# A change to a kernel

A Trainium2 kernel in raw Bass. Each change is traced through the code before it is run; then its result is given, and at the end why.

## The inputs

From the reference program:

~~~python
kernel_name = 'mk_seq_postln_d1_jaxref_r4_a4c088'
~~~

The reference program's inputs, by name, type and shape:

~~~text
L0_attn_hidden_states: float32 [2, 2048, 256]
L0_attn_w_qkv: float32 [1024, 256]
L0_attn_w_gated: float32 [512, 256]
L0_attn_w_proj: float32 [256, 512]
L0_attn_decay: float32 [8]
L0_ffn_w_gate: float32 [704, 256]
L0_ffn_w_up: float32 [704, 256]
L0_ffn_w_down: float32 [256, 704]
~~~

## The kernel

This version passes the check below. Parts that the changes do not touch are left out, as marked.

~~~python
from contextlib import ExitStack
import numpy as np
import concourse.bass as bass
from concourse import mybir
from concourse.alu_op_type import AluOpType as ALU
F32 = mybir.dt.float32
BF16 = mybir.dt.bfloat16
F32R = mybir.dt.float32r
U32 = mybir.dt.uint32
I32 = mybir.dt.int32
ACT = mybir.ActivationFunctionType
AX = mybir.AxisListType
P = 128
BATCH, SEQ, DM = 2, 2048, 256
QK, VD, HEADS = 256, 512, 8
DQ, DV = QK // HEADS, VD // HEADS
FF = 704
BLOCK = 16
KC = DM // P
CHUNKS = SEQ // P
TILES = BATCH * CHUNKS
PAIRS = QK // 2
GROUPS = 2
PER = HEADS // GROUPS
WIN = 2 * QK + 2 * VD
BANK = 512
GU = 2 * FF
GU_TILES = GU // P
VC = VD // P
FC = -(-FF // P)
F_AT = [min(P * c, FF - P) for c in range(FC)]
F_OLD = FC * P - FF
# ... lines 33 to 39 left out
H_STEPS = 4
# ... lines 41 to 48 left out
LOOP_FROM, LOOP_TO = 4, TILES // 2 - 1
PIECES = LOOP_TO - LOOP_FROM
W4 = GU_TILES * DM + KC * FF
PIECE = W4 // PIECES
assert PIECE * PIECES == W4 and PIECE % BLOCK == 0
NORMS = HEADS + 1
ZEROED = 4
WARM = 5
LAG = 3
NORM_STEPS = 8
QUAD = 4
# ... lines 60 to 65 stand in the diff
            return ctx.enter_context(nc.sbuf_tensor(name, shape, dt))
        def psum(name, shape):
            return ctx.enter_context(nc.psum_tensor(name, shape, F32))
# ... lines 69 to 81 stand in the diff
        w4 = sb("w4", [P, W4])
        wgu_hi = sb("wgu_hi", [P, KC, GU], F32R)
        wgu_lo = sb("wgu_lo", [P, KC, GU], F32R)
        powers = sb("powers", [HEADS + 1, POW_PITCH])
        dcol = sb("dcol", [HEADS, 1])
        dq = sb("dq", [P, GROUPS, P])
        shared = sb("shared", [P, 7 * HEADS * P])
        def views(buffer, *shapes):
            parts, at = [], 0
            for shape in shapes:
# ... lines 92 to 94 left out
                flat = buffer[:, at:at + size]
                parts.append(flat if len(shape) == 1 else flat.rearrange(f"p ({' '.join(axes)}) -> p {' '.join(axes)}", **dims))
# ... lines 97 to 103 stand in the diff
        xt = sb("xt", [P, 2, DM])
        tab = sb("tab", [P, 2, 2, PAIRS])
        qk_cos = sb("qk_cos", [P, 2, 2, PAIRS])
        qkT = sb("qkT", [P, 2 * GROUPS, P])
        qdT = sb("qdT", [P, GROUPS, P])
        kd = sb("kd", [P, QK])
        state = sb("state", [P, 2, GROUPS, DV])
        v_mean = sb("v_mean", [P, KC * HEADS])
        stats = sb("stats", [P, 6])
        moments = sb("moments", [P, 2, 1 + NORMS])
        var, root, rsq, fine, poly, rstd = (sb(k, [P, 2, NORMS]) for k in ("var", "root", "rsq", "fine", "poly", "rstd"))
        shift = sb("shift", [P, 2, 1])
        squares = sb("squares", [P, VD])
        opened = sb("opened", [P, 2, VD])
# ... lines 118 to 121 left out
        resid = sb("resid", [P, 2, DM])
        x1 = sb("x1", [P, TILES, DM])
        def quantiser(name, cols, bufs, **given):
            return {"amax": sb(name + "_amax", [P, cols // BLOCK]), "inv": sb(name + "_inv", [P, cols // BLOCK]),
                    "scale": sb(name + "_scale", [P, bufs, cols // BLOCK]),
                    **{k: given[k] if k in given else sb(name + "_" + k, [P, bufs, cols]) for k in ("unit", "rounder")},
                    "step": sem(name + "_step"), "rounder_ready": sem(name + "_rounder_ready"),
                    "rounded": sem(name + "_rounded"), "ready": sem(name + "_ready")}
# ... lines 130 to 134 left out
        silu, h, hq, _, h_unit, h_packed = views(
            shared, (FF,), (FF,), (2, FF), (to_state - 4 * FF,), (2, FF), (2, FF))
        h_steps, h_size = (h_packed[:, k].bitcast(BF16).rearrange("p (b k) -> p b k", k=FF) for k in range(2))
        (hT_hi, wdown_hi), (hT_lo, wdown_lo) = (
            views(w[:].rearrange("p c n -> p (c n)"), (2, FC * P), (FC, DM)) for w in (win_hi, win_lo))
        h_fp4 = quantiser("h", FF, 2, unit=h_unit, rounder=h_size)
# ... lines 141 to 146 left out
        quad = {k: sb(k + "2", [P, QUAD]) for k in ("var", "root", "rsq", "fine", "poly", "rstd", "shift")}
        ld_const, ld_proj, ld_w4, ld_decay = (sem(s) for s in ("ld_const", "ld_proj", "ld_w4", "ld_decay"))
# ... lines 149 to 154 left out
        stored = [sem("stored0"), sem("stored1")]
# ... lines 156 to 164 left out
        scores_done, ret_ready = sem("scores_done"), sem("ret_ready")
        qd_ready, kd_ready = sem("qd_ready"), sem("kd_ready")
        out_done, upd_done = sem("out_done"), sem("upd_done")
        state_summed, state_placed = sem("state_summed"), sem("state_placed")
        squared, opened_ready, heads_summed, resid_stats_done, resid_summed = (
            sem(s) for s in ("squared", "opened_ready", "heads_summed", "resid_stats_done", "resid_summed"))
        joint_step = sem("joint_step")
        rstd_ready, joint_ready, gated_ready = sem("rstd_ready"), sem("joint_ready"), sem("gated_ready")
        gated_turned, gatedT_ready, gatedT_lo_ready, y_done = (sem(s) for s in ("gated_turned", "gatedT_ready", "gatedT_lo_ready", "y_done"))
        wproj_hi_ready, wproj_lo_ready = sem("wproj_hi_ready"), sem("wproj_lo_ready")
        resid_done, x1_ready = sem("resid_done"), sem("x1_ready")
        w_turned, w_hi_ready, w_lo_ready = sem("w_turned"), sem("w_hi_ready"), sem("w_lo_ready")
        xT_done, xq_hi_ready, xq_lo_ready = sem("xT_done"), sem("xq_hi_ready"), sem("xq_lo_ready")
        gu_done = [sem(f"gu{j}_done") for j in range(3)]
        silu_done = [sem("silu0_done"), sem("silu1_done")]
# ... lines 180 to 185 stand in the diff
        xt_dram = x_tok.rearrange("b (c p) k -> c b p k", p=P)
        xf_dram = x_feat.rearrange("b (k p) (c t) -> c b p k t", p=P, t=P)
        tab_dram = tables.rearrange("(c p) f w j -> c p f w j", p=P)
        out_dram = out.rearrange("b (c p) k -> c b p k", p=P)
        w4_gu = w4[:, 0:GU_TILES * DM].rearrange("p (r k) -> p r k", k=DM)
        w4_down = w4[:, GU_TILES * DM:W4].rearrange("p (r k) -> p r k", k=FF)
        raw, wproj = views(x1[:].rearrange("p t k -> p (t k)"), (KC, WIN), (VC, DM))
        GU_COLS = [(BANK * j, min(BANK, GU - BANK * j)) for j in range(3)]
        G1 = FF - BANK
        U1 = BANK - G1
        GU_GROUPS = [(c, r, min(4, GU_TILES - r)) for c in range(KC) for r in range(0, GU_TILES, 4)]
        W_GROUPS = len(GU_GROUPS) + FC // 2
# ... lines 198 to 203 stand in the diff
        spread = lambda t: t.unsqueeze(2).to_broadcast([P, t.shape[1], BLOCK])
        def need(eng, s, value):
            if not (isinstance(value, int) and value <= 0):
                eng.wait_ge(s, value)
        def both_loops(eng, body, ffn_body, finish):
            first, last = 2 * LOOP_FROM, 2 * LOOP_TO
            for n in range(-2, first):
                body(n, n % 2, None)
            with eng.Fori(LOOP_FROM, LOOP_TO) as i:
# ... lines 213 to 218 left out
            for n in range(TILES + 5):
                finish(n)
                ffn_body(n, n % QUAD)
        def valid(n):
            return not isinstance(n, int) or 0 <= n < TILES
        def in_turn(n):
# ... lines 225 to 232 stand in the diff
            return [t for t in (n - 5, n - 4) if valid(t)]
        def columns(t, n):
            if not isinstance(n, int):
# ... lines 236 to 238 left out
        def width(n):
            return DM * len(tiles_of(n))
# ... lines 241 to 244 left out
        def _(sp):
# ... lines 246 to 257 left out
            sp.dma_start(dcol[:], decay.rearrange("(h a) -> h a", a=1)).then_inc(ld_decay, 16)
# ... lines 259 to 261 left out
            sp.dma_start(ident[:], eye).then_inc(ld_const, 16)
            sp.wait_ge(pow_step, POW_STEPS)
            sp.dma_start(pow_rows, powers[:]).then_inc(pow_saved, 16)
            sp.wait_ge(pow_saved, 16)
            sp.dma_start(flip, bass.AP(tensor=pow_dram.tensor, offset=1, ap=[[1, P], [POW_PITCH, HEADS + 1], [1, P]])).then_inc(ld_flip, 16)
            for j in range(PER):
                src = bass.AP(tensor=pow_dram.tensor, offset=j * POW_PITCH + P + 1,
                             ap=[[0, DQ], [PER * POW_PITCH, GROUPS], [1, P]])
# ... lines 270 to 276 stand in the diff
            def load_chunk(c):
                load_xf(c + 1, 0)
# ... lines 279 to 283 left out
            with sp.Fori(2, CHUNKS - 1) as c:
                load_chunk(c)
            for c in (CHUNKS - 2, CHUNKS - 1):
                for b in range(2):
                    load_xt(c, b)
# ... lines 289 to 297 stand in the diff
        def _(act):
            for j in (1, 0, 2):
                cols = slice(BANK * j, BANK * (j + 1))
                act.dma_start(raw[:, :, cols], w_in.rearrange("(c p) n -> p c n", p=P)[:, :, cols]).then_inc(ld_win[j], 16)
            def split_x(n, b):
                act.wait_ge(ld_xf[b], loads(n, b))
                need(act, g_done, n - 1)
                act.activation(x_hi[:, b], xf[:, b], ACT.Copy).then_inc(x_hi_ready, 1)
# ... lines 306 to 320 left out
            def copy_qkT(n):
# ... lines 322 to 324 left out
                act.activation(qkT[:].rearrange("p c t -> p (c t)"), turn[:], ACT.Copy).then_inc(qkT_ready, 1)
            def copy_v(n, b):
                act.wait_ge(v_done, n + 1)
                need(act, out_done, n - 1)
                act.activation(vs[:, b], proj[:, 1], ACT.Copy).then_inc(v_copied, 1)
            def open_gate(n, b):
                act.wait_ge(g_done, n + 1)
                need(act, opened_ready, n - 1)
                act.activation(gate[:, b], proj[:, 2], ACT.Silu).then_inc(gate_ready, 1)
# ... lines 334 to 340 stand in the diff
                need(act, gated_turned, n - 1)
                for k in range(HEADS):
                    cols = slice(DV * k, DV * (k + 1))
                    last = act.activation(gated[:, b, cols], opened[:, b, cols], ACT.Copy, scale=rstd[:, b, 1 + k:2 + k])
                last.then_inc(gated_ready, 1)
            def norm_x1(n):
                act.wait_ge(joint_ready, n)
                for row, t in enumerate((n - 5, n - 4)):
                    if valid(t):
                        act.activation(x1[:, t], resid[:, 1 - row], ACT.Identity, bias=shift[:, row], scale=rstd[:, row, 0:1]).then_inc(x1_ready, 1)
            def place_state(n, b):
                act.wait_ge(state_summed, n + 1)
# ... lines 353 to 359 stand in the diff
                    copy_qkT(n)
                if valid(n):
                    open_gate(n, b)
                if valid(n + 2) and not (isinstance(n, int) and n < 0):
                    split_x(n + 2, b)
                if in_turn(n - LAG):
                    copy_gatedT(n - LAG)
# ... lines 367 to 370 left out
                if carried(n - 1):
# ... lines 372 to 374 left out
                if b == 1 and tiles_of(n - 1):
                    round_x_from(n - 1)
# ... lines 377 to 383 stand in the diff
                for group in weights(n, 1):
                    turn_weights(group)
# ... lines 386 to 390 left out
            act.activation(squares[:, 0:1], moments[:, 0, 0:1], ACT.Silu)
# ... lines 392 to 411 left out
            def split_xq(n, b):
                act.wait_ge(xT_done, n + 1)
                need(act, gu_done[2], n - 1)
                need(act, xq_lo_ready, n)
                act.activation(xq_hi[:, b].rearrange("p c t -> p (c t)"), turn[:, 0:DM], ACT.Copy).then_inc(xq_hi_ready, 1)
# ... lines 417 to 421 left out
            def split_h(n, b):
                act.wait_ge(hT_done, n + 1)
                need(act, z_done, n - 1)
                act.activation(hT_hi[:, b], turned_h, ACT.Copy).then_inc(hT_hi_ready, 1)
            def norm_out(n, slot, ready):
                act.wait_ge(quad_ready, ready)
                act.activation(x1[:, n], x1[:, n], ACT.Identity, bias=quad["shift"][:, slot:slot + 1], scale=quad["rstd"][:, slot:slot + 1]).then_inc(out_ready, 1)
            def ffn_body(n, k):
# ... lines 430 to 432 left out
                if valid(n + 1):
                    split_xq(n + 1, 1 - b)
                if valid(n - 3):
                    split_h(n - 3, 1 - b)
                if valid(n):
                    open_ffn(n, 1)
                if valid(n - 1):
                    size_h(n - 1, 1 - b)
# ... lines 441 to 457 stand in the diff
                if n < 2:
                    normalise_heads(TILES - 2 + n, n)
                if n == 0:
                    norm_x1(TILES)
                elif n == 2:
                    round_x_from(TILES)
                elif n == 4:
# ... lines 465 to 471 left out
        def _(dve):
# ... lines 473 to 505 left out
            def decay_q(n):
                dve.wait_ge(qkT_ready, n + 1)
                if isinstance(n, int) and n == 0:
                    dve.wait_ge(ld_dq, 16 * PER)
                need(dve, out_done, n)
                dve.tensor_tensor(qdT[:].rearrange("p g t -> p (g t)"), turn[:, 0:GROUPS * P],
                                  dq[:].rearrange("p g t -> p (g t)"), ALU.mult).then_inc(qd_ready, 1)
            def decay_scores(n):
                dve.wait_ge(scores_done, n + 1)
                if isinstance(n, int) and n == 0:
                    dve.wait_ge(mask_ready, 1)
                need(dve, out_done, n)
                dve.tensor_tensor(ret[:].rearrange("p (j g) t -> p j (g t)", g=GROUPS), row_scores,
                                  dmask[:].rearrange("p (j g) t -> p j (g t)", g=GROUPS), ALU.mult).then_inc(ret_ready, 1)
            def add_resid(n, b):
# ... lines 521 to 527 stand in the diff
            def apply_gate(n, b):
# ... lines 529 to 535 stand in the diff
                dve.wait_ge(squared, n + 1)
                dve.tensor_reduce(moments[:, b, 2:2 + HEADS], head_cols(squares[:]), AX.X, ALU.add).then_inc(heads_summed, 1)
# ... lines 538 to 542 left out
            def sum_state(n, b):
                dve.wait_ge(upd_done, n + 1)
                need(dve, state_placed, n - 1)
                need(dve, state_summed, n)
                for g in range(GROUPS):
                    last = dve.scalar_tensor_tensor(state[:, b, g], state[:, b, g], dq[:, g, P - 1:P], upd[:, g], ALU.mult, ALU.add)
# ... lines 549 to 570 left out
            def joint_fine(n):
                dve.wait_ge(joint_step, joint_done(n) + 4)
                dve.scalar_tensor_tensor(columns_of(n, fine[:]), columns_of(n, rsq[:]), ROOT_C, columns_of(n, root[:]),
                                         ALU.add, ALU.mult).then_inc(joint_step, 1)
            def joint_fine_square(n):
                dve.wait_ge(joint_step, joint_done(n) + 5)
                z = columns_of(n, fine[:])
                dve.tensor_tensor(columns_of(n, rsq[:]), z, z, ALU.mult).then_inc(joint_step, 1)
# ... lines 579 to 605 left out
                dve.tensor_scalar(x_fp4["inv"][:, at], x_fp4["amax"][:, at], TIE_DOWN / FP4_MAX, SCALE_MIN * TIE_DOWN,
                                  ALU.mult, ALU.max).then_inc(x_fp4["step"], 1)
# ... lines 608 to 627 left out
                dve.tensor_scalar(w_fp4["scale"][:, 0], w_fp4["amax"][:], 1.0 / FP4_MAX, SCALE_MIN, ALU.mult, ALU.max)
                dve.tensor_scalar(w_fp4["inv"][:], w_fp4["amax"][:], TIE_DOWN / FP4_MAX, SCALE_MIN * TIE_DOWN, ALU.mult, ALU.max).then_inc(
                    w_fp4["step"], 1)
# ... lines 631 to 645 left out
                dve.tensor_scalar(h_fp4["scale"][:, b], h_fp4["amax"][:], 1.0 / FP4_MAX, SCALE_MIN, ALU.mult, ALU.max)
                dve.tensor_scalar(h_fp4["inv"][:], h_fp4["amax"][:], -TIE_DOWN / FP4_MAX, -SCALE_MIN * TIE_DOWN,
                                  ALU.mult, ALU.min).then_inc(h_fp4["step"], 1)
            def h_inverse(n, b):
                dve.wait_ge(h_fp4["step"], H_STEPS * n + 2)
                dve.reciprocal(h_fp4["inv"][:], h_fp4["inv"][:]).then_inc(h_fp4["step"], 1)
            def h_shift(n, b):
                dve.wait_ge(h_fp4["rounder_ready"], n + 1)
                dve.scalar_tensor_tensor(h_unit[:, b], h_size[:, b], SIZE_FROM, h_unit[:, b], ALU.max, ALU.add).then_inc(h_shifted, 1)
            def h_round(n, b):
                need(dve, h_fp4["ready"], n - 1)
                dve.wait_ge(h_shifted, n + 1)
                dve.scalar_tensor_tensor(h_steps[:, b], h_size[:, b], SIZE_FROM, h_unit[:, b], ALU.max, ALU.subtract).then_inc(h_fp4["rounded"], 1)
            def body(n, b, piece):
                joint, x, w = b == 0 and valid(n - 2), b == 1 and bool(tiles_of(n - 1)), piece is not None
# ... lines 661 to 666 stand in the diff
                    w_scale(piece)
                if x:
# ... lines 669 to 693 stand in the diff
                    joint_shift(n)
                if x:
# ... lines 696 to 759 left out
            def split_h(n, b):
                dve.wait_ge(hT_hi_ready, n + 1)
                need(dve, z_done, n - 1)
                dve.tensor_tensor(hT_lo[:, b], turned_h, hT_hi[:, b].bitcast(F32), ALU.subtract).then_inc(hT_lo_ready, 1)
            def add_out(n, b):
                dve.wait_ge(z_done, n + 1)
                if isinstance(n, int) and n == 0:
                    dve.wait_ge(x1_ready, TILES - LAG)
                dve.tensor_tensor(x1[:, n], z_of(b), x1[:, n], ALU.add).then_inc(resid2_done, 1)
            def out_stats(n, slot):
                dve.wait_ge(resid2_done, n + 1)
                dve.bn_stats(stats2[:, slot], x1[:, n]).then_inc(stats2_done, 1)
            def quad_moments(last, slots):
                dve.wait_ge(stats2_done, last + 1)
                for slot in slots:
                    done = dve.bn_aggr(moments2[:, slot], stats2[:, slot])
                done.then_inc(quad_step, 3)
            def among(slots):
                return slice(slots[0], slots[-1] + 1)
            def quad_var(done, slots):
                at = among(slots)
                dve.wait_ge(quad_step, done + 3)
                dve.tensor_scalar(quad["var"][:, at], moments2[:, at, 1], EPS, None, ALU.add).then_inc(quad_step, 1)
            def quad_guess(done, slots):
                at = among(slots)
                dve.wait_ge(quad_step, done + 4)
                dve.tensor_scalar(quad["root"][:, at].bitcast(I32), quad["var"][:, at].bitcast(I32), -0.5, float(ROOT_GUESS),
                                  ALU.mult, ALU.add).then_inc(quad_step, 1)
            def quad_square(done, slots):
                at = among(slots)
                dve.wait_ge(quad_step, done + 5)
                dve.tensor_tensor(quad["rsq"][:, at], quad["root"][:, at], quad["root"][:, at], ALU.mult).then_inc(quad_step, 1)
            def quad_product(done, slots):
                at = among(slots)
                dve.wait_ge(quad_step, done + 6)
                dve.scalar_tensor_tensor(quad["rsq"][:, at], quad["rsq"][:, at], -ROOT_K, quad["var"][:, at], ALU.mult, ALU.mult).then_inc(quad_step, 1)
            def quad_fine(done, slots):
                at = among(slots)
                dve.wait_ge(quad_step, done + 7)
                dve.scalar_tensor_tensor(quad["fine"][:, at], quad["rsq"][:, at], ROOT_C, quad["root"][:, at], ALU.add, ALU.mult).then_inc(quad_step, 1)
            def quad_fine_square(done, slots):
                at = among(slots)
                dve.wait_ge(quad_step, done + 8)
                dve.tensor_tensor(quad["rsq"][:, at], quad["fine"][:, at], quad["fine"][:, at], ALU.mult).then_inc(quad_step, 1)
            def quad_fine_product(done, slots):
                at = among(slots)
                dve.wait_ge(quad_step, done + 9)
                dve.tensor_tensor(quad["rsq"][:, at], quad["rsq"][:, at], quad["var"][:, at], ALU.mult).then_inc(quad_step, 1)
            def quad_poly(done, slots):
                at = among(slots)
                dve.wait_ge(quad_step, done + 10)
                dve.scalar_tensor_tensor(quad["poly"][:, at], quad["rsq"][:, at], ROOT_1, quad["rsq"][:, at], ALU.add, ALU.mult).then_inc(quad_step, 1)
            def quad_root(done, slots, first):
                at = among(slots)
                dve.wait_ge(quad_step, done + 11)
                need(dve, out_ready, first)
                dve.scalar_tensor_tensor(quad["rstd"][:, at], quad["poly"][:, at], ROOT_2, quad["fine"][:, at], ALU.add, ALU.mult).then_inc(quad_step, 1)
            def quad_shift(done, slots):
                at = among(slots)
                dve.wait_ge(quad_step, done + 12)
                dve.scalar_tensor_tensor(quad["shift"][:, at], moments2[:, at, 0], -1.0, quad["rstd"][:, at], ALU.mult, ALU.mult).then_inc(
                    quad_ready, len(slots))
            def whole_chain(last, done, slots, first):
# ... lines 823 to 833 left out
            def split_xq(n, b):
                dve.wait_ge(xq_hi_ready, n + 1)
                dve.tensor_tensor(xq_lo[:, b].rearrange("p c t -> p (c t)"), turn[:, 0:DM],
                                  xq_hi[:, b].rearrange("p c t -> p (c t)").bitcast(F32), ALU.subtract).then_inc(xq_lo_ready, 1)
            def gate_up(n):
                for part in silu_done:
                    dve.wait_ge(part, n + 1)
                dve.wait_ge(gu_done[2], n + 1)
                need(dve, h_fp4["step"], H_STEPS * n)
                dve.tensor_tensor(h, fresh_up, silu, ALU.mult).then_inc(h_done, 1)
            def split_gated(n):
                dve.wait_ge(gatedT_ready, n + 1)
                need(dve, y_done, n)
                dve.tensor_tensor(gatedT_lo[:], turn[:], gatedT_hi[:].bitcast(F32), ALU.subtract).then_inc(gatedT_lo_ready, 1)
            def ffn_body(n, k):
# ... lines 849 to 909 stand in the diff
                joint_square(n)
                joint_product(n)
                joint_fine(n)
                joint_fine_square(n)
# ... lines 914 to 946 left out
        def _(pool):
            def decay_k(n, b):
                pool.wait_ge(rot_ready, n + 1)
                need(pool, upd_done, n)
                if isinstance(n, int) and n == 0:
                    pool.wait_ge(mask_ready, 1)
                weight = dmask[:, :, P - 1].rearrange("p (j g) -> p g j", g=GROUPS)
                for g in range(GROUPS):
                    last = pool.tensor_tensor(kd[:, P * g:P * (g + 1)].rearrange("p (j d) -> p j d", d=DQ),
# ... lines 956 to 963 stand in the diff
                pool.wait_ge(x_fp4["step"], FP4_STEPS // 2 * (n - 4) + FP4_STEPS)
            def round_x1(n):
                unit, rounder = (x_fp4[k][:, 0, 0:width(n)] for k in ("unit", "rounder"))
                pool.wait_ge(x_fp4["rounder_ready"], n - 2)
                pool.tensor_tensor(unit, unit, rounder, ALU.add).then_inc(x_fp4["rounded"], 2)
                pool.wait_ge(x_fp4["rounded"], n - 2)
                pool.tensor_tensor(columns(steps_flat, n), unit, rounder, ALU.subtract).then_inc(x_fp4["ready"], 2)
# ... lines 971 to 974 left out
            def round_w4(piece):
                unit, rounder = w_fp4["unit"][:, 0], w_fp4["rounder"][:, 0]
                pool.wait_ge(w_fp4["rounder_ready"], piece + 1)
                pool.tensor_tensor(unit, unit, rounder, ALU.add).then_inc(w_fp4["rounded"], 1)
                pool.wait_ge(w_fp4["rounded"], 2 * piece + 1)
                pool.tensor_tensor(unit, unit, rounder, ALU.subtract).then_inc(w_fp4["rounded"], 1)
                pool.wait_ge(w_fp4["rounded"], 2 * piece + 2)
                pool.tensor_tensor(over_blocks(w4[:, bass.ds(piece * PIECE, PIECE)]), over_blocks(unit), spread(w_fp4["scale"][:, 0]),
                                   ALU.mult).then_inc(w_fp4["ready"], 1)
            def body(n, b, piece):
# ... lines 985 to 992 stand in the diff
                    round_w4(piece)
                if b == 0 and tiles_of(n - 2):
                    behind_chain(n)
                    round_x1(n - 2)
            def split_win_gate():
                cols = slice(2 * BANK, WIN)
# ... lines 999 to 1003 left out
            def rescale_x(n, b):
                pool.wait_ge(x_fp4["ready"], n + 2 + b)
                need(pool, xT_done, n - 1)
                pool.tensor_tensor(over_blocks(xq[:, b]), over_blocks(x_steps[:, n]), spread(x_scales[:, n]), ALU.mult).then_inc(xq_ready, 1)
            def h_to_unit(n, b):
                pool.wait_ge(h_fp4["step"], H_STEPS * n + 3)
                need(pool, h_fp4["rounded"], n - 1)
                pool.tensor_tensor(over_blocks(h_unit[:, b]), over_blocks(h), spread(h_fp4["inv"][:]), ALU.mult).then_inc(h_fp4["step"], 1)
            def rescale_h(n, b):
                need(pool, hT_done, n - 1)
                pool.wait_ge(h_fp4["rounded"], n + 1)
# ... lines 1015 to 1025 stand in the diff
                    round_x1(TILES - 2)
                elif n == 2:
                    round_x1(TILES)
                elif n == 6:
# ... lines 1030 to 1033 left out
        def _(pe):
            def accumulate(dst, parts):
                for k, (lhs, rhs) in enumerate(parts):
                    last = pe.matmul(dst, lhs, rhs, start=k == 0, stop=k == len(parts) - 1)
                return last
# ... lines 1039 to 1057 left out
            def turn_qk(n, b):
# ... lines 1059 to 1061 left out
                need(pe, gatedT_lo_ready, n - LAG)
                for m in range(2 * GROUPS):
                    last = pe.transpose(turn[:, P * m:P * (m + 1)], rot[:, b, P * m:P * (m + 1)], ident[:])
                last.then_inc(turned, 1)
            def scores(n):
                if isinstance(n, int) and n == 0:
                    pe.wait_ge(mask_ready, 1)
                pe.wait_ge(qkT_ready, n + 1)
# ... lines 1070 to 1075 stand in the diff
                        last = pe.matmul(row_scores[:, j, P * g:P * (g + 1)], qkT[rows, GROUPS + g], qkT[rows, g], start=True, stop=True)
                last.then_inc(scores_done, 1)
            def cross(n, b):
                pe.wait_ge(qd_ready, n + 1)
# ... lines 1080 to 1104 stand in the diff
                    pe.wait_ge(xq_lo_ready, n - (TILES - LAG) + 1)
                else:
                    pe.wait_ge(qd_ready, n + LAG + 1)
                for c in range(VC):
                    last = pe.transpose(turn[:, P * c:P * (c + 1)], gated[:, b, P * c:P * (c + 1)], ident[:])
                last.then_inc(gated_turned, 1)
            def project_out(n):
                pe.wait_ge(gatedT_lo_ready, n + 1)
# ... lines 1113 to 1120 stand in the diff
                    turn_qk(n, b)
                if valid(n + 1):
# ... lines 1123 to 1125 left out
                if in_turn(n - LAG):
                    turn_gated(n - LAG, 1 - b)
                if carried(n):
# ... lines 1129 to 1147 left out
            def flip_mask():
                pe.wait_ge(ld_flip, 16)
                for g in range(GROUPS):
                    last = pe.matmul(score[:, g], flip[:, HEADS], flip[:, PER * g:PER * (g + 1)], start=True, stop=True)
# ... lines 1152 to 1158 stand in the diff
                    for left in (rot_ready, v_copied, gate_ready, ret_ready):
                        pe.wait_ge(left, TILES)
                need(pe, w_lo_ready, group - 2)
                if group < len(GU_GROUPS):
                    c, r, count = GU_GROUPS[group]
                    for m in range(count):
                        last = pe.transpose(proj[:, group % 3, P * m:P * (m + 1)], w4_gu[:, r + m, P * c:P * (c + 1)], ident[:])
                else:
                    c = 2 * (group - len(GU_GROUPS))
                    for m in range(2):
                        for r in range(KC):
                            last = pe.transpose(proj[:, group % 3, DM * m + P * r:DM * m + P * (r + 1)],
                                                w4_down[:, r, F_AT[c + m]:F_AT[c + m] + P], ident[:])
                last.then_inc(w_turned, 1)
            def gate_up(n, b, j):
                lo, width = GU_COLS[j]
                if j == 0:
                    pe.wait_ge(xq_lo_ready, n + 1)
                    if isinstance(n, int) and n == 0:
                        pe.wait_ge(w_lo_ready, W_GROUPS)
                need(pe, silu_done[0] if j == 0 else h_done, n)
                wide(proj[:, j, 0:width], xq_hi[:, b], xq_lo[:, b], wgu_hi, wgu_lo, slice(lo, lo + width)).then_inc(gu_done[j], 1)
            def turn_h(n, b):
                pe.wait_ge(h_fp4["ready"], n + 1)
                need(pe, hT_lo_ready, n)
                for c in range(FC):
                    last = pe.transpose(score[:, c // 4, P * (c % 4):P * (c % 4 + 1)], hq[:, b, F_AT[c]:F_AT[c] + P], ident[:])
                last.then_inc(hT_done, 1)
            def turn_xq(n, b):
# ... lines 1188 to 1191 left out
                for c in range(KC):
                    last = pe.transpose(turn[:, P * c:P * (c + 1)], xq[:, b, P * c:P * (c + 1)], ident[:])
# ... lines 1194 to 1226 left out
    scale = scale_vec[None, :] ** (pos[:, None].astype(np.float64) / 512.0)
    by = (scale * DQ ** -0.5, 1.0 / scale)
# ... lines 1229 to 1235 left out
    rows = [wqkv[o + e:o + QK:2] for o in (0, QK) for e in (0, 1)] + [wqkv[2 * QK:], np.asarray(L0_attn_w_gated)]
# ... lines 1237 to 1255 left out
~~~

## The check

Each version is built for the chip and then run in the instruction-level simulator with its race detector on. The run must end, and the outputs must be finite and agree with the reference within bounds. A version can fail by a data race, a semaphore race, a deadlock, NaN or inf, wrong values, a read of memory that it has not written, or a refusal by the build. The simulator fills memory that was never written with NaN and refuses most reads of bytes that still belong to an earlier tile.

## Change 1, to the kernel above

~~~diff
--- before.py
+++ after.py
@@ -60,6 +60,9 @@
 QUAD_STEPS = 12
 def slot(h):
     return 2 * (h % PER) + h // PER
+def place(h):
+    g, j = divmod(h, PER)
+    return PER * (j // 2) + 2 * g + j % 2
 def retention_ffn(nc, x_tok, x_feat, w_in, w_proj, w_gu, w_down, decay, tables, eye, pow_dram, out):
     with ExitStack() as ctx:
         def sb(name, shape, dt=F32):
@@ -69,13 +72,12 @@
         def sem(name):
             return ctx.enter_context(nc.semaphore(name))
         turn = psum("turn", [P, BANK])
-        wide_banks = psum("wide_banks", [P, 5, BANK])
+        wide_banks = psum("wide_banks", [P, 7, BANK])
         proj, score = wide_banks[:, 0:3], wide_banks[:, 3:5]
         row_scores = wide_banks[:, 1:5, 0:GROUPS * P]
-        mixed = psum("mixed", [P, BANK])
-        upd_y = psum("upd_y", [P, GROUPS * DV + DM])
-        upd = upd_y[:, 0:GROUPS * DV].rearrange("p (g v) -> p g v", v=DV)
-        y = upd_y[:, GROUPS * DV:]
+        mixed = wide_banks[:, 5:7, DM:BANK]
+        y = score[:, 1, DM:BANK]
+        upd = wide_banks[:, 6, 0:GROUPS * DV].rearrange("p (g v) -> p g v", v=DV)
         ident = sb("ident", [P, P])
         win_hi = sb("win_hi", [P, KC, WIN], F32R)
         win_lo = sb("win_lo", [P, KC, WIN], F32R)
@@ -97,7 +99,7 @@
                 at += size
             return parts
         rot, vs, gate, gated, state_bd, ret, dmask = views(
-            shared, (2, 2 * QK), (2, VD), (2, VD), (2, VD), (2, GROUPS, PER * DV), (HEADS, P), (HEADS, P))
+            shared, (2, 2 * QK), (2, VD), (2, VD), (2, VD), (2, GROUPS, 2 * DV), (HEADS, P), (HEADS, P))
         xf = sb("xf", [P, 2, KC, P])
         x_hi = sb("x_hi", [P, 2, KC, P], F32R)
         x_lo = sb("x_lo", [P, 2, KC, P], F32R)
@@ -180,6 +182,7 @@
         h_done = sem("h_done")
         hT_done, hT_hi_ready, hT_lo_ready, z_done = sem("hT_done"), sem("hT_hi_ready"), sem("hT_lo_ready"), sem("z_done")
         resid2_done, stats2_done, quad_step = sem("resid2_done"), sem("stats2_done"), sem("quad_step")
+        last_ready = sem("last_ready")
         quad_ready, out_ready, xq_ready = sem("quad_ready"), sem("out_ready"), sem("xq_ready")
         pow_rows = bass.AP(tensor=pow_dram.tensor, offset=0, ap=[[POW_PITCH, HEADS + 1], [1, POW_PITCH]])
         flip = wgu_lo[:, 0, 0:(HEADS + 1) * P].bitcast(F32).rearrange("p (h t) -> p h t", t=P)
@@ -198,6 +201,7 @@
         W_PARTS = [range(0, 3), range(3, 5), range(5, W_GROUPS)]
         flat = lambda t: t.rearrange("p g t -> p (g t)")
         turned_h, fresh_up = flat(score)[:, 0:FC * P], flat(proj[:, 1:3])[:, G1:G1 + FF]
+        halves = lambda t: t.rearrange("p (r c) -> p r c", r=2)
         head_cols = lambda t: t.rearrange("p (h v) -> p h v", v=DV)
         x1_flat, steps_flat, scales_flat = (t[:].rearrange("p t k -> p (t k)") for t in (x1, x_steps, x_scales))
         over_blocks = lambda t: t.rearrange("p (b e) -> p b e", e=BLOCK)
@@ -225,8 +229,10 @@
             return valid(n) and valid(n + LAG)
         def weights(n, part):
             return W_PARTS[part] if isinstance(n, int) and n == TILES - 1 else ()
+        def y_of(n):
+            return wide_banks[:, 6, 0:DM] if isinstance(n, int) and n >= TILES - LAG else y
         def z_of(b):
-            return (y if b else mixed[:, 0:DM])
+            return wide_banks[:, 5 + b, 0:DM]
         def carried(n):
             return valid(n) and valid(n + BATCH)
         def tiles_of(n):
@@ -270,7 +276,8 @@
                 sp.dma_start(dq[DQ * j:DQ * (j + 1)], src).then_inc(ld_dq, 16)
             load_xf(1, 0)
             load_xf(1, 1)
-            sp.dma_start(wproj[:], w_proj.rearrange("(c p) n -> p c n", p=P)).then_inc(ld_proj, 16)
+            for r in range(2):
+                sp.dma_start(wproj[:, 2 * r:2 * r + 2], w_proj.rearrange("(g r p) n -> r p g n", g=GROUPS, p=P)[r]).then_inc(ld_proj, 16)
             sp.dma_start(w4_gu, w_gu.rearrange("(r p) k -> p r k", p=P)).then_inc(ld_w4, 16)
             sp.dma_start(w4_down, w_down.rearrange("(r p) k -> p r k", p=P)).then_inc(ld_w4, 16)
             load_tab(1)
@@ -289,9 +296,12 @@
             def store(c, b):
                 sp.wait_ge(out_ready, 2 * c + b + 1)
                 sp.dma_start(out_dram[c, b], x1[:, 2 * c + b]).then_inc(stored[b], 16)
-            with sp.Fori(0, CHUNKS) as c:
+            with sp.Fori(0, CHUNKS - 1) as c:
                 for b in range(2):
                     store(c, b)
+            for b in range(2):
+                sp.wait_ge(last_ready, b + 1)
+                sp.dma_start(out_dram[CHUNKS - 1, b], x1[:, TILES - 2 + b]).then_inc(stored[b], 16)
             for b in range(2):
                 sp.wait_ge(stored[b], 16 * CHUNKS)
         @block.scalar
@@ -334,7 +344,7 @@
             def square_heads(n):
                 act.wait_ge(out_done, n + 1)
                 need(act, heads_summed, n)
-                act.activation(squares[:], mixed[:], ACT.Square, scale=DV ** -0.5).then_inc(squared, 1)
+                act.activation(halves(squares[:]), mixed, ACT.Square, scale=DV ** -0.5).then_inc(squared, 1)
             def normalise_heads(n, b):
                 act.wait_ge(rstd_ready, n + 2 - b)
                 act.wait_ge(opened_ready, n + 1)
@@ -353,7 +363,7 @@
                 act.wait_ge(out_done, n + 1)
                 for j in range(PER):
                     rows = slice(DQ * j, DQ * (j + 1))
-                    last = act.activation(state_bd[rows, b, :, DV * j:DV * (j + 1)], state[rows, b], ACT.Copy)
+                    last = act.activation(state_bd[rows, b, :, DV * (j % 2):DV * (j % 2 + 1)], state[rows, b], ACT.Copy)
                 last.then_inc(state_placed, 1)
             def body(n, b, piece):
                 if valid(n):
@@ -377,7 +387,7 @@
                 if valid(n + 1):
                     copy_v(n + 1, 1 - b)
                 if isinstance(n, int) and n == 0:
-                    act.wait_ge(ld_proj, 16)
+                    act.wait_ge(ld_proj, 32)
                     act.activation(wproj_hi[:], wproj, ACT.Copy).then_inc(wproj_hi_ready, 1)
                 if valid(n):
                     square_heads(n)
@@ -441,17 +451,18 @@
                 if k == 3 and valid(n - 11) and valid(n):
                     for slot in (0, 1):
                         norm_out(n - 11 + slot, slot, n - 7)
-                if k == 0 and valid(n - 12) and valid(n - 1):
+                if k == 0 and valid(n - 12) and valid(n):
                     for slot in (2, 3):
                         norm_out(n - 12 + slot, slot, n - 8)
-                if isinstance(n, int) and n == TILES + 1:
+                if n == TILES + 1:
+                    for slot in (2, 3):
+                        norm_out(TILES - 3 * QUAD + slot, slot, TILES - 2 * QUAD)
+                elif n == TILES + 2:
                     for slot in range(QUAD):
                         norm_out(TILES - 2 * QUAD + slot, slot, TILES - QUAD)
-                elif isinstance(n, int) and n == TILES + 2:
+                elif n == TILES + QUAD:
                     for slot in (0, 1):
-                        norm_out(TILES - QUAD + slot, slot, TILES - 2)
-                elif isinstance(n, int) and n >= TILES + 3:
-                    norm_out(n - 5, (n - 5) % QUAD, n - 4)
+                        norm_out(TILES - QUAD + slot, slot, TILES)
             def finish(n):
                 if n < LAG:
                     copy_gatedT(TILES - LAG + n)
@@ -521,7 +532,7 @@
                 dve.wait_ge(y_done, n + 1)
                 dve.wait_ge(ld_xt[b], loads(n, b))
                 need(dve, x1_ready, n - 1)
-                dve.tensor_tensor(resid[:, b], y, xt[:, b], ALU.add).then_inc(resid_done, 1)
+                dve.tensor_tensor(resid[:, b], y_of(n), xt[:, b], ALU.add).then_inc(resid_done, 1)
             def resid_stats(n, b):
                 dve.wait_ge(resid_done, n + 1)
                 dve.bn_stats(stats[:], resid[:, b]).then_inc(resid_stats_done, 1)
@@ -529,7 +540,8 @@
                 dve.wait_ge(squared, n + 1)
                 dve.wait_ge(gate_ready, n + 1)
                 need(dve, gated_ready, n - 1)
-                dve.tensor_tensor(opened[:, b], mixed[:], gate[:, b], ALU.mult).then_inc(opened_ready, 1)
+                dve.tensor_tensor(opened[:, b].rearrange("p (r g c) -> p r g c", r=2, g=GROUPS), mixed.rearrange("p r (g c) -> p r g c", g=GROUPS),
+                                  gate[:, b].rearrange("p (g r c) -> p r g c", g=GROUPS, r=2), ALU.mult).then_inc(opened_ready, 1)
             def sum_squares(n, b):
                 need(dve, resid_stats_done, n - LAG + 1)
                 need(dve, joint_ready, n - b)
@@ -661,6 +673,10 @@
                 if joint:
                     joint_var(n)
                     joint_guess(n)
+                if valid(n):
+                    decay_q(n)
+                if valid(n):
+                    decay_scores(n)
                 if x:
                     x_scale(n - 1)
                 if w and b == 1:
@@ -669,25 +685,22 @@
                     x_inverse(n - 1)
                 if w and b == 1:
                     w_inverse(piece)
-                if valid(n):
-                    decay_q(n)
                 if joint:
                     joint_square(n)
                     joint_product(n)
-                    joint_fine(n)
-                    joint_fine_square(n)
-                if valid(n):
-                    decay_scores(n)
                 if w and b == 1:
                     w_unit(piece)
                     w_exponent(piece)
                 if in_turn(n - LAG):
                     split_gated(n - LAG)
+                if joint:
+                    joint_fine(n)
                 for group in weights(n, 0):
                     turn_weights(group)
                 if carried(n):
                     sum_state(n, b)
                 if joint:
+                    joint_fine_square(n)
                     joint_fine_product(n)
                     joint_poly(n)
                     joint_root(n)
@@ -849,61 +862,102 @@
                 b = k % 2
                 slots = range(QUAD)
                 out, quant = valid(n - 5), valid(n - 1)
-                first = n - QUAD - (QUAD + k)
-                spread_chain = (not isinstance(n, int) or n < TILES) and valid(first)
+                first = n - 2 * QUAD - k
+                chain = valid(first) and n < TILES
                 done = QUAD_STEPS // QUAD * first
+                if n > TILES:
+                    return last_bodies(n, b, slots)
                 if out:
                     add_out(n - 5, 1 - b)
                 if quant:
                     dve.wait_ge(h_done, n)
                     h_max(n - 1)
                 if out:
-                    out_stats(n - 5, (k - 5) % QUAD)
+                    out_stats(n - 5, (n - 5) % QUAD)
                 if quant:
                     h_scale(n - 1, 1 - b)
-                if spread_chain and k == 0:
-                    quad_moments(n - 5, slots)
-                if quant:
-                    h_inverse(n - 1, 1 - b)
-                if spread_chain:
-                    if k == 1:
-                        quad_var(done, slots)
-                    elif k == 2:
-                        quad_fine(done, slots)
-                    elif k == 3:
-                        quad_root(done, slots, first)
-                if valid(n + 1):
-                    split_xq(n + 1, 1 - b)
-                if spread_chain:
-                    if k == 1:
-                        quad_guess(done, slots)
+                if chain:
+                    if k == 0:
+                        quad_moments(n - 5, slots)
+                    elif k == 1:
+                        quad_square(done, slots)
                     elif k == 2:
                         quad_fine_square(done, slots)
                     elif k == 3:
-                        quad_shift(done, slots)
+                        quad_root(done, slots, first)
+                if quant:
+                    h_inverse(n - 1, 1 - b)
+                if n == TILES:
+                    h_to_unit(n - 1, 1 - b)
+                if valid(n + 1):
+                    split_xq(n + 1, 1 - b)
                 if valid(n - 3):
                     split_h(n - 3, 1 - b)
-                if spread_chain:
-                    if k == 1:
-                        quad_square(done, slots)
+                if valid(n):
+                    gate_up(n)
+                if chain:
+                    if k == 0:
+                        quad_var(done, slots)
+                    elif k == 1:
+                        quad_product(done, slots)
                     elif k == 2:
                         quad_fine_product(done, slots)
-                if valid(n):
-                    gate_up(n)
-                if spread_chain:
-                    if k == 1:
-                        quad_product(done, slots)
+                    elif k == 3:
+                        quad_shift(done, slots)
+                if n == TILES:
+                    quad_moments(n - 5, slots)
+                    quad_var(done, slots)
+                    quad_guess(done, slots)
+                    quad_square(done, slots)
+                if quant:
+                    h_shift(n - 1, 1 - b)
+                if chain:
+                    if k == 0:
+                        quad_guess(done, slots)
+                    elif k == 1:
+                        quad_fine(done, slots)
                     elif k == 2:
                         quad_poly(done, slots)
                 if quant:
-                    h_shift(n - 1, 1 - b)
                     h_round(n - 1, 1 - b)
-                if isinstance(n, int) and n == TILES:
-                    whole_chain(TILES - 5, QUAD_STEPS * (TILES // QUAD - 2), slots, TILES - 2 * QUAD)
-                elif isinstance(n, int) and n == TILES + 2:
-                    whole_chain(TILES - 3, QUAD_STEPS * (TILES // QUAD - 1), range(0, 2), TILES - QUAD)
-                elif isinstance(n, int) and n >= TILES + 3:
-                    whole_chain(n - 5, QUAD_STEPS * (TILES // QUAD + n - TILES - 3), range((n - 5) % QUAD, (n - 5) % QUAD + 1), TILES - QUAD)
+                if n == TILES:
+                    rescale_h(n - 1, 1 - b)
+            def last_bodies(n, b, slots):
+                done = QUAD_STEPS * (TILES // QUAD - 2)
+                if n == TILES + 1:
+                    split_h(TILES - 2, 0)
+                    add_out(TILES - 4, 0)
+                    out_stats(TILES - 4, 0)
+                    quad_product(done, slots)
+                    quad_fine(done, slots)
+                    quad_fine_square(done, slots)
+                    quad_fine_product(done, slots)
+                elif n == TILES + 2:
+                    add_out(TILES - 3, 1)
+                    split_h(TILES - 1, 1)
+                    out_stats(TILES - 3, 1)
+                    quad_poly(done, slots)
+                    quad_root(done, slots, TILES - 2 * QUAD)
+                    quad_shift(done, slots)
+                else:
+                    add_out(n - 5, 1 - b)
+                    out_stats(n - 5, (n - 5) % QUAD)
+                if n == TILES + QUAD:
+                    whole_chain(TILES - 1, done + QUAD_STEPS, slots, TILES - QUAD)
+                    for t in (TILES - 2, TILES - 1):
+                        norm_last(t, t % QUAD)
+            def norm_last(n, slot):
+                dve.wait_ge(quad_ready, TILES)
+                dve.tensor_scalar(x1[:, n], x1[:, n], quad["rstd"][:, slot:slot + 1], quad["shift"][:, slot:slot + 1],
+                                  ALU.mult, ALU.add).then_inc(last_ready, 1)
+            def h_to_unit(n, b):
+                dve.wait_ge(h_fp4["step"], H_STEPS * n + 3)
+                dve.wait_ge(h_fp4["rounded"], n - 1)
+                dve.tensor_tensor(over_blocks(h_unit[:, b]), over_blocks(h), spread(h_fp4["inv"][:]), ALU.mult).then_inc(h_fp4["step"], 1)
+            def rescale_h(n, b):
+                dve.wait_ge(hT_done, n - 1)
+                dve.wait_ge(h_fp4["rounded"], n + 1)
+                dve.tensor_tensor(over_blocks(hq[:, b]), over_blocks(h_steps[:, b]), spread(h_fp4["scale"][:, b]), ALU.mult).then_inc(h_fp4["ready"], 1)
             def joint_chain(n):
                 joint_var(n)
                 joint_guess(n)
@@ -956,8 +1010,8 @@
                                               rot[:, b, QK + P * g:QK + P * (g + 1)].rearrange("p (j d) -> p j d", d=DQ),
                                               weight[:, g].unsqueeze(2).to_broadcast([P, PER, DQ]), ALU.mult)
                 last.then_inc(kd_ready, 1)
-            def behind_fine(n):
-                pool.wait_ge(joint_step, NORM_STEPS // 2 * (n - 2) + 6)
+            def behind_queries(n):
+                pool.wait_ge(qd_ready, n + 1)
             def behind_chain(n):
                 pool.wait_ge(joint_ready, n)
             def behind_x_exponent(n):
@@ -985,8 +1039,8 @@
                 if carried(n):
                     decay_k(n, b)
                 if valid(n + 2) and not (isinstance(n, int) and n < 0):
-                    if b == 0 and valid(n - 2):
-                        behind_fine(n)
+                    if valid(n - 2):
+                        behind_queries(n)
                     split_x(n + 2, b)
                 if piece is not None and b == 1:
                     behind_x_exponent(n - 1)
@@ -1015,11 +1069,11 @@
                 pool.tensor_tensor(over_blocks(hq[:, b]), over_blocks(h_steps[:, b]), spread(h_fp4["scale"][:, b]), ALU.mult).then_inc(h_fp4["ready"], 1)
             def ffn_body(n, k):
                 b = k % 2
-                if valid(n - 1):
+                if valid(n - 1) and n < TILES:
                     h_to_unit(n - 1, 1 - b)
                 if valid(n + 2):
                     rescale_x(n + 2, b)
-                if valid(n - 1):
+                if valid(n - 1) and n < TILES:
                     rescale_h(n - 1, 1 - b)
             def finish(n):
                 if n == 0:
@@ -1070,6 +1124,7 @@
                 pe.wait_ge(v_copied, n + 1)
                 pe.wait_ge(gate_ready, n + 1)
                 need(pe, ret_ready, n)
+                need(pe, resid_done, n - LAG)
                 for g in range(GROUPS):
                     for j in range(PER):
                         rows = slice(DQ * j, DQ * (j + 1))
@@ -1080,25 +1135,31 @@
                 need(pe, state_placed, n - 1)
                 need(pe, opened_ready, n)
                 for g in range(GROUPS):
-                    pe.matmul(mixed[:, PER * DV * g:PER * DV * (g + 1)], qdT[:, g], state_bd[:, b, g],
-                              start=g == 0, stop=False, skip_group_check=True)
+                    for r in range(2):
+                        rows = slice(2 * DQ * r, 2 * DQ * (r + 1))
+                        last = pe.matmul(mixed[:, r, 2 * DV * g:2 * DV * (g + 1)], qdT[rows, g], state_bd[rows, b, g],
+                                         start=g == 0, stop=False, skip_group_check=True)
+                if carried(n):
+                    last.then_inc(upd_done, 1)
             def mix(n, b):
                 pe.wait_ge(ret_ready, n + 1)
+                if carried(n):
+                    pe.wait_ge(state_summed, n + 1)
                 for k in range(HEADS):
-                    last = pe.matmul(mixed[:, DV * k:DV * (k + 1)], ret[:, slot(k)], vs[:, b, DV * k:DV * (k + 1)],
-                                     start=False, stop=k == HEADS - 1, skip_group_check=True)
+                    r, at = place(k) // PER, place(k) % PER
+                    last = pe.matmul(mixed[:, r, DV * at:DV * (at + 1)], ret[:, slot(k)], vs[:, b, DV * k:DV * (k + 1)],
+                                     start=False, stop=k >= HEADS - 2, skip_group_check=True)
                 last.then_inc(out_done, 1)
             def update(n, b):
                 pe.wait_ge(kd_ready, n + 1)
                 pe.wait_ge(v_copied, n + 1)
                 need(pe, state_summed, n)
-                need(pe, resid_done, n - LAG)
+                need(pe, opened_ready, n)
                 for g in range(GROUPS):
                     for j in range(PER):
                         k = PER * g + j
-                        last = pe.matmul(upd[DQ * j:DQ * (j + 1), g], kd[:, DQ * k:DQ * (k + 1)], vs[:, b, DV * k:DV * (k + 1)],
-                                         start=True, stop=True)
-                last.then_inc(upd_done, 1)
+                        pe.matmul(upd[DQ * j:DQ * (j + 1), g], kd[:, DQ * k:DQ * (k + 1)], vs[:, b, DV * k:DV * (k + 1)],
+                                  start=True, stop=True)
             def turn_gated(n, b):
                 pe.wait_ge(gated_ready, n + 1)
                 if isinstance(n, int) and n >= TILES - LAG:
@@ -1113,8 +1174,11 @@
                 if isinstance(n, int) and n == 0:
                     pe.wait_ge(wproj_lo_ready, 1)
                 need(pe, resid_done, n)
-                pe.wait_ge(state_summed, n + LAG + 1 if not isinstance(n, int) else min(n + LAG + 1, TILES - BATCH))
-                accumulate(y, [(t[:, P * c:P * (c + 1)], w[:, c]) for t, w in
+                if isinstance(n, int) and n >= TILES - LAG:
+                    pe.wait_ge(opened_ready, TILES)
+                else:
+                    pe.wait_ge(ret_ready, n + LAG + 1)
+                accumulate(y_of(n), [(t[:, P * c:P * (c + 1)], w[:, c]) for t, w in
                                ((gatedT_hi, wproj_hi), (gatedT_hi, wproj_lo), (gatedT_lo, wproj_hi)) for c in range(VC)]).then_inc(y_done, 1)
             def body(n, b, piece):
                 if valid(n):
@@ -1152,7 +1216,7 @@
                 last.then_inc(mask_turned, 1)
             pe.wait_ge(zeroed, 1)
             for _ in range(WARM):
-                pe.matmul(turn[:], state_bd[:, 0, 0, 0:P], state_bd[:, 0].rearrange("p g v -> p (g v)"), start=True, stop=True)
+                pe.matmul(turn[:], state_bd[:, 0, 0], state_bd[:].rearrange("p b g v -> p (b g v)"), start=True, stop=True)
             def turn_weights(group):
                 if group == 0:
                     pe.wait_ge(w_fp4["ready"], PIECES + 1)
~~~

### Trace

1. The diff, hunk by hunk.
   - `place(h)` gives a new head order.
   - PSUM: `wide_banks` grows to 7 banks and `turn` keeps one, so 8 in all. `mixed` is wide banks 5 and 6 at columns 256:512, `y` is bank 4 at 256:512, `upd` is bank 6 at 0:128.
   - `state_bd` becomes (2, 2, 128). New names are `last_ready`, `halves` and `y_of`; `z_of` now gives banks 5 and 6, columns 0:256.
   - SP: `wproj` loads in two DMAs, and the last two stores wait on `last_ready`.
   - ACT: `square_heads`, `place_state`, the `ld_proj` wait and the tail `norm_out` calls.
   - DVE: `add_resid`, `apply_gate`, body order, the FFN chain, `last_bodies`, `norm_last`, `h_to_unit` and `rescale_h`.
   - Pool: `behind_queries`, and no h work at n = TILES.
   - PE: `scores`, `cross`, `mix`, `update`, `project_out` and the warm-up.

2. Head order from `place`. h = 4g + j goes to 4(j//2) + 2g + j%2. Heads 0,1 take places 0,1; heads 4,5 take places 2,3; heads 2,3 take places 4,5; heads 6,7 stay at 6,7. With r = j//2, the half r of `mixed` holds column 128g + 64(j%2).

3. Does `cross` agree? `place_state` writes rows 32j at columns 64(j%2), for both g. `cross` multiplies rows 64r to 64r+63 of `qdT[:, g]` by the same rows of `state_bd`, into `mixed[:, r, 128g:128g+128]`. For j = 3: rows 96:128, column 64, r = 1, so place 5 for g = 0, which is head 3. `mix` writes head k to `mixed[:, place//4, 64*(place%4)]`. The two agree.

4. Accumulation bits in bank 6. The Trainium skill's PSUM page says a starting matmul clears the whole bank's bits on its quadrants. Could `update`, with `start=True`, clear bits between `cross` and `mix`? The `upd_done` increment now sits on the last matmul of `cross`, so `update` must be issued first; the calls themselves are among the left-out lines. Then `cross` at g = 0 clears bank 5 (r = 0) and bank 6 (r = 1) once each, g = 1 finds clear bits and overwrites, and `mix` adds. `upd` keeps its data, since only bits are cleared.

5. Row tiles in `cross`: r = 0 writes bank 5 and r = 1 writes bank 6. The skill's warning on different row tiles writing one bank is therefore not met.

6. Bank 6 collisions. DVE reads `upd` in `sum_state` after `upd_done`, that is after `cross`; `mix` waits for `state_summed, n + 1` when carried. `update` waits for `opened_ready, n`, and `apply_gate` waits for `squared`, so both readers of the old `mixed` are finished.

7. Does the `mix` wait on `state_summed` close a cycle? DVE before `sum_state(n)` needs `qkT_ready`, `scores_done`, `gatedT_ready` and joint steps. `turn_gated(n - LAG)` is issued on PE ahead of the carried block. DVE's `decay_scores(n)` needs `scores(n)`, whose call is in the unseen PE lines. `opened_ready, n` comes from the preceding DVE body. No printed cycle.

8. Bank 4, `y` against `row_scores`: `project_out(n - LAG)` waits for `ret_ready, n + 1`, so the score read is over. `scores(n)` waits for `resid_done, n - LAG`, so the previous `y` is read. For tiles 29 to 31, `y_of` is bank 6 and the wait is `opened_ready, TILES`. That leaves `score` free for `turn_h`.

9. Next, `square_heads`: `halves(squares)` is (2, 256), the same shape as `mixed`, so squares land in place order. `sum_squares` reduces 64 columns at a time, so moments and `rstd[:, b, 1 + k]` are also by place. `normalise_heads` applies rstd k to `opened` columns 64k. This is consistent if `opened` is in place order.

10. `wproj`: `"(g r p) n -> r p g n"`[r] puts rows 256g + 128r into chunk 2r + g. Gated chunk 2r + g holds heads 4g + 2r and the one after it, that is rows 256g + 128r. This matches place order. The two DMAs raise `ld_proj` to 32 and ACT waits for 32.

11. `apply_gate`. Output: `opened[:, b].rearrange("p (r g c) -> p r g c", ...)`, axes (r, g, c). In0: `mixed.rearrange("p r (g c) -> p r g c", ...)`, axes (r, g, c). In1: `gate[:, b].rearrange("p (g r c) -> p r g c", g=GROUPS, r=2)`. Here too the axes come out as (r, g, c).
    - Both leading sizes are 2, so the shapes agree and no shape check can object.
    - Element [0, 1] of output and `mixed` is r = 0, g = 1: heads 4,5. Element [0, 1] of the gate view is r = 0, g = 1, offset 256: heads 4,5.
    - Element [1, 0]: `mixed` holds heads 2,3, and the gate is at offset 128: heads 2,3.
    - Elements [0, 0] and [1, 1] are right.

12. Could the gate itself be in place order? `open_gate` copies `proj[:, 2]` straight through Silu. The weight rows end in `np.asarray(L0_attn_w_gated)`, the diff does not touch that host code, and the version before multiplied the same gate by head-ordered `mixed`. So `gate` is in head order, and the rearrange as written permutes it into place order. Each of the eight heads gets its own gate in every tile.

13. FFN chain counts: n = 8 gives first = 0, with moments at 3, var 4 and guess 5; n = 9 reaches 8; n = 10 reaches 11; n = 11 gives root 12 and `quad_ready` 4. At n = 31 tiles 20,21 are normalised, and at n = 33 tiles 22,23 (ready 24). At n = 32 done = 72 serves tiles 24 to 27, and `quad_root` at n = 34 needs `out_ready` 24, which n = 33 supplies. At n = 36 the base is 84, `quad_ready` reaches 32, and `out_ready` 30 serves the 15 looped chunks. These counts close.

14. DVE's `rescale_h(31)` now raises `h_fp4["ready"]` beside Pool's `rescale_h(30)`. Its printed waits are `hT_done, 30` and `rounded, 32`, and neither names Pool's tile 30. Could PE's wait for 31 be met by DVE's increment? The printed lines do not order the two; `size_h`, left out, may do so. This remains a possibility only. `step` is ordered, since `gate_up(31)` waits for 124.

15. Remaining: the warm-up reads both halves of `state_bd` after `zeroed` 1, and the memset is left out. `shared` now uses 6656 columns, and the h views end at 6912 of 7168.

16. Weighing. A gate mispairing in `apply_gate` would act on every schedule and reach every output through `gated`. The `ready` increments from two engines are the competing risk, resting partly on unseen lines. The forecast is finite but wrong values.

Verdict before the run: it gives wrong values (chance of passing: 4 in 100).

### Result

The version failed with a semaphore race.

~~~text
SemaphoreRace: DVE (I-3145) increments semaphore 111:h_ready from 31 to 32 and is not ordered after PE (I-6465)'s wait for it >= 31, which can be met by Pool (I-3659) (incremented it to 31) and also by this update: on hardware the wait may pass after either.
~~~

## Why change 1 failed

Another version passed the same check. Against the failing version:

~~~diff
--- before.py
+++ after.py
@@ -955,7 +955,7 @@
                 dve.wait_ge(h_fp4["rounded"], n - 1)
                 dve.tensor_tensor(over_blocks(h_unit[:, b]), over_blocks(h), spread(h_fp4["inv"][:]), ALU.mult).then_inc(h_fp4["step"], 1)
             def rescale_h(n, b):
-                dve.wait_ge(hT_done, n - 1)
+                dve.wait_ge(hT_done, n)
                 dve.wait_ge(h_fp4["rounded"], n + 1)
                 dve.tensor_tensor(over_blocks(hq[:, b]), over_blocks(h_steps[:, b]), spread(h_fp4["scale"][:, b]), ALU.mult).then_inc(h_fp4["ready"], 1)
             def joint_chain(n):
~~~

The semaphore is `h_ready`. Before the change every increment of it came from Pool's `rescale_h`. The change moves tile 31 to DVE: Pool stops at `if valid(n - 1) and n < TILES`, and DVE runs `rescale_h(n - 1, 1 - b)` at n = 32.

PE's `turn_h(30)` executes `pe.wait_ge(h_fp4["ready"], n + 1)`, a wait for 31. Pool's tile 30 raises the count to 31, and DVE's tile 31 raises it to 32. DVE's waits are `hT_done` 30, set by `turn_h(29)`, and its own `rounded` 32. Neither follows PE's wait for 31 or Pool's increment to 31. The deciding rule is the message's: an update that could also meet a wait must be ordered after it, or after the increments that the wait counted.

In the repair `dve.wait_ge(hT_done, n)` waits for 31. Only `turn_h(30)` supplies that, after its own wait has passed, so Pool alone can meet the wait. This is a real order, hence a cure.

Chip: if DVE's increment landed before Pool's, PE would transpose `hq[:, 0]` before tile 30 was written there. The reported race means that no other wait excludes that order (not run).

The trace in hindsight. Step 14 found the right pair and the right count, then left it as "a possibility only". It asked whether DVE's increment could meet PE's wait for 31, and left the order to `size_h`. It did not carry the question through the printed waits: is DVE's increment ordered after PE's wait for 31, or after Pool's increment to 31? `dve.wait_ge(hT_done, n - 1)` with n = 31 gives 30, which reaches only `turn_h(29)`; that arithmetic was available in print.

Step 16 put wrong values first, from a gate mispairing. The passing version keeps `gate[:, b].rearrange("p (g r c) -> p r g c", g=GROUPS, r=2)` unchanged and passed the check. The printed line's second and third axes are (r, g), the same as in `opened` and `mixed`. So no head is mispaired there. Step 12 took the gate's head order from `np.asarray(L0_attn_w_gated)` and from the product that the change replaces, and the rearrange brings that order into place order.

To carry over. When a change gives one tile's increment of a shared semaphore to a second engine, check, for every earlier wait it could meet, that this increment is ordered after the wait or after the increments that the wait counts, for instance through a semaphore that the waiting engine raises afterwards.
